# A change to a kernel

A Trainium2 kernel in raw Bass. Each change is traced through the code before it is run; then its result is given, and at the end why.

## The inputs

From the reference program:

~~~python
kernel_name = 'mk_gnn_ffn_d2_gnn_r8_3bb911'
~~~

The reference program's inputs, by name, type and shape:

~~~text
x: float32 [12500, 256]
src: int32 [212500]
dst: int32 [212500]
edge_weight: float32 [212500]
L0_gnn_W1: float32 [256, 64]
L0_gnn_b1: float32 [64]
L0_gnn_W2: float32 [64, 32]
L0_gnn_b2: float32 [32]
L0_gnn_Wd1: float32 [32, 64]
L0_gnn_bd1: float32 [64]
L0_gnn_Wd2: float32 [64, 256]
L0_gnn_bd2: float32 [256]
L0_ffn_sW1: float32 [256, 256]
L0_ffn_sb1: float32 [256]
L0_ffn_sW2: float32 [256, 128]
L0_ffn_sb2: float32 [128]
L0_ffn_sW3: float32 [128, 256]
L0_ffn_sb3: float32 [256]
L0_ffn_eW1: float32 [4, 256, 128]
L0_ffn_eb1: float32 [4, 128]
L0_ffn_eW2: float32 [4, 128, 64]
L0_ffn_eb2: float32 [4, 64]
L0_ffn_eW3: float32 [4, 64, 256]
L0_ffn_eb3: float32 [4, 256]
L0_ffn_gW: float32 [256, 4]
L0_ffn_gb: float32 [4]
L1_gnn_W: float32 [256, 256]
L1_gnn_attn_l: float32 [8, 32]
L1_gnn_attn_r: float32 [8, 32]
L1_ffn_attention_mask: float32 [8, 1, 1, 512]
L1_ffn_wr: float32 [256, 1]
L1_ffn_br: float32 [1]
L1_ffn_w1: float32 [256, 1024]
L1_ffn_b1: float32 [1024]
L1_ffn_w2: float32 [1024, 256]
L1_ffn_b2: float32 [256]
~~~

## The kernel

This version passes the check below. Parts that the changes do not touch are left out, as marked.

~~~python
import numpy as np
import concourse.bass as bass
from concourse import mybir
from contextlib import ExitStack
F32, BF16, I32 = mybir.dt.float32, mybir.dt.bfloat16, mybir.dt.int32
ALU, ACT, AX = mybir.AluOpType, mybir.ActivationFunctionType, mybir.AxisListType
P = 128
N, D = 12500, 256
E = 212500
TILES = -(-E // P)
TB = -(-TILES // P)
GW = 4
WIN = -(-N // P)
GROUPS = -(-WIN // GW)
W = GROUPS * GW
NP = W * P
SECT = 8
UNROLL = 4 * SECT
BLOCKS = -(-(TILES + WIN - 1) // UNROLL)
STEPS = BLOCKS * UNROLL
QUAD = 4
WBITS = 7
assert W <= 1 << WBITS
SLOTS = 1 << WBITS
LANES = 64
# ... lines 26 to 29 left out
CH1, CH2 = 64, 32
HEADS, HD = 8, 32
# ... lines 32 to 39 left out
ds = bass.ds
class Own:
    def __init__(self, eng, sem):
        self.eng, self.sem, self.base, self.k = eng, sem, 0, 0
# ... lines 44 to 46 left out
    def wait(self, back=0):
# ... lines 48 to 53 left out
    def turn(self, start, it, per):
# ... lines 55 to 78 left out
class Phase:
# ... lines 80 to 88 left out
    def sb(self, name, shape, dt=F32):
        return self.stack.enter_context(self.nc.sbuf_tensor(f"{self.name}_{name}", shape, dt))
    def ps(self, name, shape, dt=F32):
        return self.stack.enter_context(self.nc.psum_tensor(f"{self.name}_{name}", shape, dt))
    def sem(self, name):
        self.sems.append(self.nc.alloc_semaphore(f"{self.name}_{name}"))
        return self.sems[-1]
# ... lines 96 to 99 left out
def constants(nc, K):
    with Phase(nc, "const") as ph:
        made, fixed = ph.sem("made"), ph.sem("fixed")
# ... lines 103 to 124 left out
def schedule(nc, K, src, dst, ew):
    with Phase(nc, "sch") as ph:
# ... lines 127 to 147 left out
        iotas, chain = ph.sem("iotas"), ph.sem("chain")
# ... lines 149 to 151 left out
        rel_ready, tp_done, tp_free, key_ready, place_ready, stored, src_turned, src_kept = (
# ... lines 153 to 182 left out
        def _(pool):
# ... lines 184 to 189 left out
            for i in range(SB):
                pool.indirect_dma_start(out=se[:, i, :], out_offset=None, in_=K.etd,
                                        in_offset=bass.IndirectOffsetOnAxis(ap=tcol[:, i:i + 1], axis=0)
# ... lines 193 to 285 left out
def degrees(nc, K):
    U, NB = UNROLL // 2, 2 * BLOCKS
    with Phase(nc, "deg") as ph:
        ew3 = ph.sb("ew3", [P, SP, 3], BF16)
        r = ph.sb("r", [P, SP])
        sel = ph.sb("sel", [P, U, P], BF16)
# ... lines 292 to 299 left out
        pw = ph.ps("pw", [P, W])
        split, chain = ph.sem("split"), ph.sem("chain")
        sel_free, sel_ready, part_free = (ph.sem(x) for x in ("sel_free", "sel_ready", "part_free"))
# ... lines 303 to 388 left out
def rstd_of(nc, K):
    with Phase(nc, f"rstd{nc.next_id()}") as ph:
        eps, eps_ready, rooted, chain = ph.sb("eps", [P, 1]), ph.sem("eps_ready"), ph.sem("rooted"), ph.sem("chain")
# ... lines 392 to 414 left out
def load_x(nc, K, x):
# ... lines 416 to 418 left out
    with Phase(nc, "load") as ph:
        st = ph.sb("st", [P, GW, 8])
        zeroed, chain, passed = ph.sem("zeroed"), ph.sem("chain"), ph.sem("passed")
        loaded = [ph.sem(f"loaded{i}") for i in range(len(pieces) + 1)]
        block = ph.block()
        @block.sync
        def _(sp):
# ... lines 426 to 428 left out
            sp.wait_ge(zeroed, 1)
            sp.dma_start(K.x[0:tail, N // P, :], x[N // P * P:N, :]).then_inc(loaded[-1], 16)
        @block.vector
        def _(dve):
            own = Own(dve, chain)
            own.then(dve.memset(K.x[:, N // P:W, :], 0.0))
            dve.sem_inc(zeroed, 1)
# ... lines 436 to 442 left out
def normal(act, K, xn, g, done):
    for i in range(GW):
        w = g * GW + i
        ins = act.activation(xn[:, i, :], K.x[:, ds(w, 1), :].rearrange("p a c -> p (a c)"), ACT.Identity,
                             bias=K.nmr[:, ds(w, 1)], scale=K.rs[:, ds(w, 1)])
# ... lines 448 to 453 left out
def first_table(nc, K, w1):
    with Phase(nc, "t1") as ph:
# ... lines 456 to 460 left out
        loaded, normed, turned, kept, mm_done, scaled, stored = (
            ph.sem(x) for x in ("loaded", "normed", "turned", "kept", "mm_done", "scaled", "stored"))
# ... lines 463 to 466 left out
            def body(g, h):
                act.wait_ge(turned, g + 1)
                normal(act, K, xn[h], g, normed)
            over_groups(act, body)
        @block.tensor
        def _(pe):
# ... lines 473 to 475 left out
            def body(g, h):
                pe.wait_ge(normed, g + 1)
                pe.wait_ge(kept, g + 1)
                turn_rows(nc, K, xn[h], px[h], turned)
                pe.wait_ge(kept, g + 3)
                pe.wait_ge(scaled, g + 1)
                for i in range(GW):
                    for k in range(2):
                        ins = nc.tensor.matmul(pm[h][:, i, :], xt[h][:, k, i * P:(i + 1) * P], wt[:, k, :],
                                               start=(k == 0), stop=(k == 1))
                ins.then_inc(mm_done, 1)
            over_groups(pe, body)
        @block.vector
        def _(dve):
            def body(g, h):
                dve.wait_ge(turned, g + 3)
                dve.tensor_copy(xt[h][:, :, :], px[h][:, :, :]).then_inc(kept, 1)
                dve.wait_ge(mm_done, g + 1)
                for i in range(GW):
                    w = g * GW + i
                    ins = dve.tensor_scalar(K.acc1[:, ds(w, 1), :].rearrange("p a c -> p (a c)"), pm[h][:, i, :],
                                            K.dis[:, ds(w, 1)], None, ALU.mult)
                ins.then_inc(scaled, 1)
            over_groups(dve, body)
        @block.sync
        def _(sp):
            sp.dma_start(wt[:, :, :], w1.rearrange("(k p) c -> p k c", p=P)).then_inc(loaded, 16)
            sp.wait_ge(scaled, GROUPS + 2)
            sp.dma_start(K.t1.rearrange("(w p) c -> p w c", p=P), K.acc1[:, :, :]).then_inc(stored, 16)
            sp.wait_ge(stored, 16)
# ... lines 506 to 508 left out
            for i in range(QUAD)]
def quad_windows(eng, K, quad):
    return unpack(eng.bass, eng.value_load(K.wpack[0:1, ds(quad, 1)]))
def quad_slots(pe, K, quad):
    word = pe.value_load(K.spack[0:1, ds(quad, 1)], min_val=0, max_val=(1 << WBITS * QUAD) - 1)
    slots = [pe.bass.s_assert_within((word >> (WBITS * i)) & (SLOTS - 1), 0, SLOTS - 1,
# ... lines 515 to 545 stand in the diff
                pool.memset(K.x[:, N // P:W, :], 0.0).then_inc(zeroed, 1)
            with pool.Fori(0, TURNS) as b:
                for j in range(SLOTS // SECT):
                    pool.wait_ge(idx_ready, b * (SLOTS // SECT) + j + 1)
# ... lines 550 to 556 stand in the diff
            if x is not None:
                sp.wait_ge(zeroed, 1)
                for w, n in pieces:
                    sp.dma_start(K.x[:, w:w + n, :], x[w * P:(w + n) * P, :].rearrange("(w p) c -> p w c", p=P)
                                 ).then_inc(x_loaded, 16)
                sp.dma_start(K.x[0:tail, N // P, :], x[N // P * P:N, :]).then_inc(x_loaded, 16)
            sp.sem_inc(arrived, LANES)
            with sp.Fori(0, TURNS) as b:
                for k in range(SLOTS):
                    sp.wait_ge(gathered[k % LANES], b * (16 * SLOTS // LANES) + 16 * (k // LANES + 1))
                    sp.sem_inc(arrived, 1)
            if x is not None:
                sp.wait_ge(x_loaded, 16 * (len(pieces) + 1))
        @block.vector
        def _(dve):
            def select(q, first):
# ... lines 573 to 576 left out
                ins.then_inc(sel_ready, 1)
            dve.sem_inc(added, 1)
            select(0, 0)
            with dve.Fori(0, STEPS // (RING * QUAD)) as b:
                for q in range(RING):
# ... lines 582 to 584 left out
                    dve.wait_ge(mm_done, UNROLL + s + QUAD)
                    for i in range(QUAD):
                        a = acc[:, ds(ws[i], 1), :].rearrange("p a c -> p (a c)")
                        dve.wait_ge(added, s + i + 1)
                        dve.tensor_tensor(a, a, pm[q][:, i, :], ALU.add).then_inc(added, 1)
        @block.tensor
        def _(pe):
            pe.sem_inc(mm_done, UNROLL)
            with pe.Fori(0, STEPS // (RING * QUAD)) as b:
                for q in range(RING):
                    slots, landed = quad_slots(pe, K, b * RING + q)
                    pe.wait_ge(sel_ready, b * RING + q + 1)
                    pe.wait_ge(arrived, landed)
# ... lines 598 to 601 left out
                    ins.then_inc(mm_done, QUAD)
def row_bias(sp, tile, bias, sem):
    sp.dma_start(tile, bias.unsqueeze(0).to_broadcast([P, bias.shape[0]])).then_inc(sem, 16)
# ... lines 605 to 607 left out
        ins = dve.scalar_tensor_tensor(out=u[:, i, :], in0=acc[:, ds(w, 1), :].rearrange("p a c -> p (a c)"),
                                       scalar=K.dis[:, ds(w, 1)], in1=bias, op0=ALU.mult, op1=ALU.add)
    return ins
def second_table(nc, K, b1, w2):
    with Phase(nc, "t2") as ph:
# ... lines 613 to 618 left out
        loaded, summed, relued, turned, kept, mm_done, scaled, stored, passed = (
            ph.sem(x) for x in ("loaded", "summed", "relued", "turned", "kept", "mm_done", "scaled", "stored",
# ... lines 621 to 623 left out
        def _(dve):
            dve.wait_ge(loaded, 32)
            dve.sem_inc(scaled, 2)
            scaled_sums(dve, K, u[0], K.acc1, bt[:, :], 0).then_inc(summed, 1)
            def body(g, h):
                if not (isinstance(g, int) and g == GROUPS - 1):
                    dve.wait_ge(relued, g + 2)
                    scaled_sums(dve, K, u[1 - h], K.acc1, bt[:, :], g + 1).then_inc(summed, 1)
                dve.wait_ge(mm_done, g + 3)
                for i in range(GW):
                    w = g * GW + i
                    ins = dve.tensor_scalar(K.acc2[:, ds(w, 1), :].rearrange("p a c -> p (a c)"), pm[h][:, i, :],
                                            K.dis[:, ds(w, 1)], None, ALU.mult)
                ins.then_inc(scaled, 1)
            over_groups(dve, body)
        @block.scalar
        def _(act):
            act.sem_inc(turned, 2)
            act.sem_inc(mm_done, 2)
            act.sem_inc(relued, 1)
            def body(g, h):
                act.wait_ge(summed, g + 1)
                act.wait_ge(turned, g + 1)
                act.activation(v[h][:, :, :], u[h][:, :, :], ACT.Relu).then_inc(relued, 1)
                act.wait_ge(turned, g + 3)
                act.wait_ge(mm_done, g + 1)
                act.activation(ht[h][:, :], pt[h][:, :], ACT.Copy).then_inc(kept, 1)
# ... lines 651 to 654 left out
            def body(g, h):
                pe.wait_ge(relued, g + 2)
                gate(pe, passed)
                for i in range(GW):
                    ins = nc.tensor.transpose(pt[h][:, i * P:(i + 1) * P], v[h][:, i, :], K.ident[:, :])
                ins.then_inc(turned, 1)
                pe.wait_ge(kept, g + 1)
                pe.wait_ge(scaled, g + 1)
                for i in range(GW):
                    ins = nc.tensor.matmul(pm[h][:, i, :], ht[h][:, i * P:(i + 1) * P], wt[:, :], start=True, stop=True)
                ins.then_inc(mm_done, 1)
# ... lines 666 to 673 left out
def decode(nc, K, b2, wd1, bd1, wd2, bd2):
    ends = lambda g, n: isinstance(g, int) and g + n >= GROUPS
    with Phase(nc, "dec") as ph:
# ... lines 677 to 699 left out
        def _(dve):
            own = Own(dve, chain)
            def scale(g, h):
# ... lines 703 to 712 left out
            def body(g, h):
                own.turn(start, g, 2 * GW + 2)
                if not ends(g, 3):
                    dve.wait_ge(turned, g + 2)
                    scale(g + 3, 1 - h)
                dve.wait_ge(sig_done, g + 3)
                xg = K.x[:, ds(g * GW, GW), :]
                own.then(dve.tensor_tensor(xg, xg, sg[h][:, :, :], ALU.add))
                dve.sem_inc(used, 1)
                stats_of(dve, own, K, st, xg, g * GW, GW, passed)
# ... lines 723 to 739 left out
            def body(g, h):
                if not ends(g, 2):
                    act.wait_ge(d_done, g + 1)
                    latent(g + 2, h)
                if not ends(g, 1):
                    act.wait_ge(o_done, g + 1)
                    hidden(g + 1, 1 - h)
                act.wait_ge(o_done, g + 2)
                act.wait_ge(used, g + 1)
                act.activation(sg[h][:, :, :], po[h][:, :, :], ACT.Sigmoid).then_inc(sig_done, 1)
# ... lines 750 to 752 left out
        def _(pe):
            def turn(g, h):
# ... lines 755 to 766 left out
            def body(g, h):
                if not ends(g, 2):
                    pe.wait_ge(z_kept, g + 2)
                    turn(g + 2, h)
                pe.wait_ge(d_kept, g + 1)
                if not ends(g, 1):
                    pe.wait_ge(z_kept, g + 2)
                    widen(g + 1, 1 - h)
                pe.wait_ge(sig_done, g + 1)
                for i in range(GW):
                    ins = nc.tensor.matmul(po[h][:, i, :], dt[h][:, i * P:(i + 1) * P], w2t[:, :], start=True, stop=True)
                ins.then_inc(o_done, 1)
            over_groups_by_two(pe, body)
MOE_RING = 9
def mixture(nc, K, a):
# ... lines 782 to 784 left out
    BANKS = 3
    assert (2 * R) % BANKS == 0
    with Phase(nc, "moe") as ph:
# ... lines 788 to 846 left out
            def body(g, h):
                sp.wait_ge(added, g + 2)
                sp.dma_start(K.xd[slice_rows(g), :].rearrange("(w p) c -> p w c", p=P), K.x[:, ds(g * GW, GW), :]
                             ).then_inc(spilled, 16)
# ... lines 851 to 855 left out
        def _(pe):
# ... lines 857 to 877 left out
            def body(g, h):
                at = lambda i: ring[(R * h + i) % BANKS]
                def first(m):
# ... lines 881 to 927 left out
        def _(act):
            def normal_row(g, h, i):
                w = g * GW + i
                ins = act.activation(xn[h][:, i, :], K.x[:, ds(w, 1), :].rearrange("p a c -> p (a c)"), ACT.Identity,
                                     bias=K.nmr[:, ds(w, 1)], scale=K.rs[:, ds(w, 1)])
# ... lines 933 to 959 left out
            def body(g, h):
                at = lambda i: ring[(R * h + i) % BANKS]
# ... lines 962 to 984 left out
        def _(dve):
            own = Own(dve, chain)
            tt, X4 = dve.tensor_tensor, [P, GW, NE]
# ... lines 988 to 1036 left out
            def body(g, h):
                own.turn(start, g, PER)
                if not last(g):
                    columns(g + 1, 1 - h)
                    dve.wait_ge(g5_done, g + 1)
                    gates(g + 1)
                for q in range(PAIRS):
                    dve.wait_ge(gb_done, g * PAIRS + q + 1)
                    dve.wait_ge(ring_kept, g * R + BANKS + L1 + 1 + q + 1)
                    tt(e2t[:, q, :], e2[:, q, :], px[:, q, :], ALU.mult).then_inc(e2t_kept, 1)
                dve.wait_ge(out_done, g + 1)
                xg = K.x[:, ds(g * GW, GW), :]
                own.then(dve.tensor_tensor(xg, xg, po[:, :, :], ALU.add))
                dve.sem_inc(added, 1)
                stats_of(dve, own, K, st, xg, g * GW, GW, passed)
                if not last(g):
                    assert own.k == PER, own.k
            over_groups_by_two(dve, body)
            inverse_roots(dve, own, K, settled, rooted)
def project(nc, K, w, al, ar):
    with Phase(nc, "proj") as ph:
        WC, H1 = D + 2 * HEADS, HD + 1
        wt = ph.sb("wt", [P, 2, WC])
        at = ph.sb("at", [P, 2, D])
# ... lines 1061 to 1066 left out
        loaded, normed, turned, kept, mm_done, f_kept, chain, w_ready, a2_kept = (
            ph.sem(x) for x in ("loaded", "normed", "turned", "kept", "mm_done", "f_kept", "chain", "w_ready",
                                "a2_kept"))
        stored = [ph.sem(f"stored{i}") for i in range(2)]
# ... lines 1071 to 1081 left out
            def body(g, h):
                rows = slice_rows(g)
                sp.wait_ge(f_kept, g + 2)
                sp.dma_start(K.ftd[rows, :].rearrange("(w p) c -> p w c", p=P), ft[h][:, :, 0:RW]).then_inc(stored[h], 16)
# ... lines 1086 to 1093 left out
            def body(g, h):
                if not far(g):
                    act.wait_ge(turned, g + 1)
                    normal(act, K, xn[h], g + 2, normed)
                act.wait_ge(mm_done, g + 2)
                act.wait_ge(stored[h], (g - h) * 8 + 16)
                act.wait_ge(a2_kept, g + 1)
                heads = ft[h][:, :, 0:HEADS * H1].rearrange("p w (h d) -> p w h d", d=H1)
                act.activation(heads[:, :, :, 0:HD], pf[:, :, 0:D].rearrange("p w (h d) -> p w h d", d=HD), ACT.Copy)
                act.activation(ft[h][:, :, HEADS * H1:RW + HEADS], pf[:, :, D:WC], ACT.Copy).then_inc(f_kept, 1)
            over_groups_by_two(act, body)
        @block.tensor
        def _(pe):
            pe.sem_inc(kept, 1)
            pe.sem_inc(mm_done, 1)
            def turn(g, h):
# ... lines 1110 to 1115 left out
            def body(g, h):
                if not last(g):
                    turn(g + 1, 1 - h)
                pe.wait_ge(kept, g + 2)
                pe.wait_ge(f_kept, g + 1)
                for i in range(GW):
                    for k in range(2):
                        ins = nc.tensor.matmul(pf[:, i, 0:WC], xt[h][:, k, i * P:(i + 1) * P], wt[:, k, :],
                                               start=(k == 0), stop=(k == 1))
                ins.then_inc(mm_done, 1)
            over_groups_by_two(pe, body)
        @block.vector
        def _(dve):
            own = Own(dve, chain)
            for h in range(2):
                heads = ft[h][:, :, 0:HEADS * H1].rearrange("p w (h d) -> p w h d", d=H1)
                dve.memset(heads[:, :, :, HD], 1.0).then_inc(a2_kept, 1)
# ... lines 1133 to 1143 left out
            def body(g, h):
                if not last(g):
                    dve.wait_ge(mm_done, g + 1)
                    columns(g + 1, 1 - h)
                dve.wait_ge(f_kept, g + 2)
                dve.tensor_copy(K.a2[:, ds(g * GW, GW), :], ft[h][:, :, RW:RW + HEADS]).then_inc(a2_kept, 1)
# ... lines 1150 to 1152 left out
def segment_flags(nc, K):
    with Phase(nc, "flag") as ph:
# ... lines 1155 to 1158 left out
        loaded, chain, made, stored = (ph.sem(x) for x in ("loaded", "chain", "made", "stored"))
        block = ph.block()
        @block.sync
        def _(sp):
# ... lines 1163 to 1167 left out
            sp.wait_ge(made, 1)
            sp.dma_start(K.fld.rearrange("(b p) e -> p b e", p=P), flb[:, :, :]).then_inc(stored, 16)
            for i in range(2):
                sp.dma_start(K.thd[i, :].rearrange("(b p) -> p b", p=P), th[:, i, :]).then_inc(stored, 16)
            sp.wait_ge(stored, 48)
        @block.vector
        def _(dve):
# ... lines 1175 to 1183 left out
            dve.sem_inc(made, 1)
def attention(nc, K):
    SEGS, SECTS = P // HEADS, 6
    NB, NQ, SLOTS = STEPS // SEGS, SEGS // QUAD, SECTS * SECT
    PERIOD, PARTS, LONG = 3, 3, 9
    H1 = HD + 1
    SLOT = SEGS + 1
    WIDTH = HEADS * H1
    TURNS = (NB - 3) // LONG
    assert PERIOD * SEGS == SLOTS and SEGS == 2 * SECT and LONG % PERIOD == 0 and TURNS * LONG + 2 < NB
    with Phase(nc, "att") as ph:
        idx = ph.sb("idx", [P, SLOTS], I32)
        rows = ph.sb("rows", [P, SLOTS, RW])
        sel = ph.sb("sel", [P, SEGS, P])
        bc = ph.sb("bc", [P, SEGS, P], BF16)
        sel_t = ph.sb("sel_t", [P, SEGS, P], BF16)
        a2b = ph.sb("a2b", [P, W, PARTS, HEADS], BF16)
        other = ph.sb("other", [P, PERIOD])
        a1 = ph.sb("a1", [P, SEGS, HEADS])
# ... lines 1203 to 1205 left out
        th = ph.sb("th", [1, 2, HEADS, SLOT])
        rv = ph.sb("rv", [1, 2, HEADS * SLOT + 1])
        ro = ph.sb("ro", [1, 2, HEADS * SLOT + 1])
        rc = ph.sb("rc", [1, 2, SEGS, HEADS])
        cc = ph.sb("cc", [P, 2])
        uv = ph.sb("uv", [P, 2, P + HEADS])
# ... lines 1212 to 1233 stand in the diff
                for i in range(LONG):
                    body(turn, i, True, True)
            for b in range(TURNS * LONG, NB):
                body(b // LONG, b % LONG, b < NB - 1, b < NB - 2)
        block_of = lambda turn, i: turn * LONG + i
        slot = lambda i, s: i % PERIOD * SEGS + s
        @block.sync
        def _(sp):
            def places(n):
                sp.dma_start(bc[:, :, :].rearrange("p s e -> p (s e)"),
                             K.reld[ds(n * (SEGS * P), SEGS * P)].unsqueeze(0).to_broadcast([P, SEGS * P])
                             ).then_inc(bc_loaded, 16)
            def flags(n):
                sp.dma_start(fl[:, :], K.fld[ds(n * SEGS, SEGS), :].unsqueeze(1).to_broadcast([SEGS, HEADS, P + 2])
                             ).then_inc(fl_loaded, 16)
                for d in range(2):
# ... lines 1250 to 1256 stand in the diff
            places(1)
            sp.wait_ge(m_ready, 1)
# ... lines 1259 to 1273 stand in the diff
                pool.wait_ge(idx_ready, turn * SECTS + j + 1)
                pool.sem_inc(taken, 1)
                for k in range(j * SECT, (j + 1) * SECT):
                    pool.indirect_dma_start(out=rows[:, k, :], out_offset=None, in_=K.ftd,
                                            in_offset=bass.IndirectOffsetOnAxis(ap=idx[:, k:k + 1], axis=0)
                                            ).then_inc(gathered[j], 16)
            with pool.Fori(0, STEPS // SLOTS) as turn:
                for j in range(SECTS):
                    section(turn, j)
            for j in range(STEPS % SLOTS // SECT):
                section(STEPS // SLOTS, j)
        @block.scalar
        def _(act):
            def take(section, j):
                act.activation(idx[:, j * SECT:(j + 1) * SECT], K.edges[:, 0, ds(section * SECT, SECT)], ACT.Copy
                               ).then_inc(idx_ready, 1)
            def attention_of(turn, i):
                use, third = divmod(i, PERIOD)
                for k in range(2):
                    j = 2 * third + k
                    act.wait_ge(gathered[j], turn * (LONG // PERIOD * SECT * 16) + (use + 1) * SECT * 16)
                    ins = act.activation(a1[:, k * SECT:(k + 1) * SECT, :],
                                         rows[:, j * SECT:(j + 1) * SECT, HEADS * H1:RW], ACT.Copy)
                ins.then_inc(a1_ready, 1)
            def distances(n):
                act.wait_ge(bc_loaded, n * 16 + 16)
                act.activation(sel_t[:, :, :], bc[:, :, :], ACT.Abs, bias=K.ncol[:, 0:1]).then_inc(apart, 1)
            def columns(n, i):
                act.wait_ge(apart, n + 1)
                act.activation(sel_t[:, :, :], sel_t[:, :, :], ACT.Relu, bias=K.ones[:, 0:1], scale=-1.0
                               ).then_inc(t_ready, 1)
                act.wait_ge(t_ready, n + 1)
                act.activation(other[:, i % PERIOD:i % PERIOD + 1], sel_t[:, 0, 0:1], ACT.Copy, bias=1.0, scale=-1.0).then_inc(o_ready, 1)
            def ends(n):
                act.wait_ge(row_done, n + 1)
                for d in range(2):
                    ins = act.activation(
                        rv[0:1, d, 0:HEADS * SLOT].rearrange("a (h s) -> a s h", s=SLOT)[:, 1 - d:SLOT - d, :],
                        pr[:, d, :].rearrange("a (s h) -> a s h", h=HEADS), ACT.Copy)
                ins.then_inc(row_kept, 1)
            def carries(n):
                act.wait_ge(row_scanned, n + 1)
                act.activation(rc[:, :, :, :],
                               ro[0:1, :, 1:HEADS * SLOT + 1].rearrange("a d (h s) -> a d s h", s=SLOT)[:, :, 0:SEGS, :],
                               ACT.Copy).then_inc(carry_kept, 1)
            def weights(n):
# ... lines 1320 to 1326 stand in the diff
            columns(0, 0)
            attention_of(0, 0)
            ends(0)
            carries(0)
            weights(0)
            act.wait_ge(a_done, 1)
# ... lines 1333 to 1337 left out
            def body(turn, i, more, most):
                b = block_of(turn, i)
                n, m = b + 1, b + 2
                def refill(k):
                    act.wait_ge(mm_done, b * SEGS + (k + 1) * SECT)
                    if not isinstance(turn, int) or 2 * b + k + SECTS < STEPS // SECT:
                        take(b * 2 + (k + SECTS), (2 * i + k) % SECTS)
                if more:
                    weights(n)
                if most:
                    act.wait_ge(a_done, n + 1)
                    distances(m)
                refill(0)
                if most:
                    columns(m, i + 2)
                    attention_of(turn, i + 2)
                    ends(m)
                refill(1)
                if most:
                    carries(m)
            blocks(act, body)
        @block.tensor
        def _(pe):
            mm, turn_ = nc.tensor.matmul, nc.tensor.transpose
            def heads_turned(n):
                pe.wait_ge(a1_ready, n + 1)
                turn_(px, a1[:, :, :].rearrange("p s h -> p (s h)"), K.ident[:, :]).then_inc(x_turned, 1)
            def own_places(n, q):
                at = [a2b[:, ds(w, 1), :, :].rearrange("p a c h -> p (a c h)")
# ... lines 1367 to 1370 left out
            def own_attention(n, at):
                pe.wait_ge(t_ready, n + 1)
                pe.wait_ge(a2_kept, n + 1)
                gate(pe, passed)
                for s in range(SEGS):
                    ins = mm(pa[:, s * PARTS * HEADS:(s + 1) * PARTS * HEADS], sel_t[:, s, :], at[s], start=True,
                             stop=True)
                ins.then_inc(a_done, 1)
# ... lines 1379 to 1382 left out
            def carries_turned(n):
                pe.wait_ge(carry_kept, n + 1)
                for d in range(2):
                    ins = mm(pc[:, d:d + 1], rc[0:1, d, :, :].rearrange("a s h -> a (s h)"), K.ones[0:1, 0:1],
                             start=True, stop=True)
                ins.then_inc(col_done, 1)
            def maxima_turned(n):
                pe.wait_ge(m_ready, n + 1)
# ... lines 1391 to 1402 stand in the diff
                    mm(pm[k][:, 0:WIDTH], sel[:, s, :], rows[:, slot(i, s), 0:WIDTH],
                       start=True, stop=True).then_inc(mm_done, 1)
            pe.wait_ge(split, 1)
            for n in range(2):
                heads_turned(n)
                ends_turned(n)
                own_attention(n, [a for q in range(NQ) for a in own_places(n, q)])
# ... lines 1410 to 1412 left out
            def body(turn, i, more, most):
                b = block_of(turn, i)
                n, m = b + 1, b + 2
                at = []
                sums(b, i, 0, 0, 2)
                if more:
                    pe.wait_ge(c_kept, b + 2)
                factor(b)
                if more:
                    maxima_turned(n)
                sums(b, i, 0, 2, QUAD)
                if most:
                    at += own_places(m, 0) + own_places(m, 1)
                sums(b, i, 1)
                if most:
                    at += own_places(m, 2)
                sums(b, i, 2)
                if most:
                    at += own_places(m, 3)
                    heads_turned(m)
                sums(b, i, 3, 0, 2)
                if most:
                    ends_turned(m)
                sums(b, i, 3, 2, QUAD)
                if most:
                    own_attention(m, at)
                    carries_turned(m)
            blocks(pe, body)
        @block.vector
        def _(dve):
            own = Own(dve, chain)
            tt, scan = dve.tensor_tensor, dve.tensor_tensor_scan
# ... lines 1445 to 1447 left out
            dve.sem_inc(set_up, 1)
            dve.sem_inc(added, QUAD)
            for c in range(PARTS):
                own.then(dve.tensor_copy(a2b[:, :, c, :], K.a2[:, :, :]))
                if c < PARTS - 1:
# ... lines 1453 to 1464 stand in the diff
                dve.wait_ge(x_turned, n + 1)
                own.then(scan(my[:, :], fl[:, 0:P], px, NEG, ALU.add, ALU.max))
                scan(mx[:, ::-1], fl[:, P:0:-1], my[:, ::-1], NEG, ALU.add, ALU.max).then_inc(local_done, 1)
            def along(n):
                dve.wait_ge(th_loaded, n * 32 + 32)
# ... lines 1470 to 1478 left out
                own.did(dve.tensor_copy(by_head(rv[0:1, 0, 0:width])[:, :, 0], by_head(ro[0:1, 0, 1:width + 1])[:, :, SEGS]))
            def joined(n):
                dve.wait_ge(a_done, n + 1)
                own.then(dve.tensor_reduce(a2[:, :].rearrange("p (s h) -> p s h", h=HEADS),
                                           pa.rearrange("p (s c h) -> p s h c", c=PARTS, h=HEADS), AX.X, ALU.add))
                dve.sem_inc(a2_kept, 1)
            def crossing(n):
                dve.wait_ge(col_done, n + 1)
                own.then(dve.tensor_copy(cc[:, :], pc))
                dve.sem_inc(c_kept, 1)
# ... lines 1489 to 1491 left out
            def exponents(n):
                dve.wait_ge(m_turned, n + 1)
                own.wait()
                flat = a1[:, :, :].rearrange("p s h -> p (s h)")
                first, e = slice(0, HEADS), slice(P, P + HEADS)
# ... lines 1497 to 1504 left out
                tt(df[:, :], uv[:, 0, :], uv[:, 1, :], ALU.subtract).then_inc(d_ready, 1)
            def weigh(b, i, q):
                if q == 0:
                    dve.wait_ge(p_ready, b + 1)
# ... lines 1509 to 1511 left out
                tt(r, r, p.unsqueeze(3).to_broadcast([P, QUAD, HEADS, H1]), ALU.mult).then_inc(weighed, 1)
            flat_acc = K.acc[:, :, :, :].rearrange("p w h d -> p (w h d)")
            def places(b, q):
                ws = quad_windows(dve, K, b * NQ + q)
                at = [flat_acc[:, ds(w * WIDTH, WIDTH)] for w in ws]
# ... lines 1517 to 1521 left out
                return at, counts
            def rescale(b, i, where):
                at, order = where
                a = at[0].rearrange("p (h d) -> p h d", d=H1)
                dve.wait_ge(o_ready, b + 1)
                dve.wait_ge(f_done, b + 1)
                dve.wait_ge(added, order[0])
                own.then(dve.scalar_tensor_tensor(out=a, in0=pf.unsqueeze(2).to_broadcast([P, HEADS, H1]),
                                                  scalar=other[:, i % PERIOD:i % PERIOD + 1], in1=a, op0=ALU.add, op1=ALU.mult))
            def add(b, q, where, k0=0, k1=QUAD):
                at, order = where
                for k in range(k0, k1):
                    dve.wait_ge(added, order[k])
                    if k % 2 == 0:
                        dve.wait_ge(mm_done, order[k] - (QUAD - 2))
                    tt(at[k], at[k], pm[k][:, 0:WIDTH], ALU.add).then_inc(added, 1)
# ... lines 1538 to 1545 stand in the diff
            crossing(0)
            whole(0)
            exponents(0)
            for q in range(NQ - 1):
                weigh(0, 0, q)
            local(1)
# ... lines 1552 to 1555 left out
            def body(turn, i, more, most):
                b = block_of(turn, i)
                n, m = b + 1, b + 2
                own.turn(start, b, PER)
                if not more:
                    own.base -= AHEAD
                weigh(b, i, 3)
                where = places(b, 0)
                if more:
# ... lines 1565 to 1572 stand in the diff
                where = places(b, 1)
                add(b, 1, where)
# ... lines 1575 to 1582 stand in the diff
                if more:
                    weigh(n, i + 1, 1)
                where = places(b, 3)
                if most:
                    along(m)
                add(b, 3, where)
                if most:
                    joined(m)
                    crossing(m)
# ... lines 1592 to 1598 stand in the diff
    far = lambda g: isinstance(g, int) and g >= GROUPS - 2
    with Phase(nc, "elu") as ph:
        wrt, brt = ph.sb("wrt", [P, D]), ph.sb("brt", [P, 1])
        xg, o, m, xv, bs = ([ph.sb(f"{x}{i}", [P, GW, D]) for i in range(2)] for x in ("xg", "o", "m", "xv", "bs"))
        xr = [ph.sb(f"xr{i}", [P, GW, RN]) for i in range(2)]
        st = [ph.sb(f"st{i}", [P, GW, 8]) for i in range(2)]
# ... lines 1605 to 1608 left out
        weights_in = ph.sem("weights_in")
        loaded, rows_out, base_out = ([ph.sem(f"{x}{i}") for i in range(2)] for x in ("loaded", "rows_out", "base_out"))
        chain, passed, low_ready, exped, used, settled, rooted, scaled, normed, based, weighted = (
            ph.sem(x) for x in ("chain", "passed", "low_ready", "exped", "used", "settled", "rooted", "scaled", "normed",
# ... lines 1613 to 1615 left out
        def _(sp):
# ... lines 1617 to 1619 left out
            sp.dma_start(wrt[:, :], wr.rearrange("c a -> a c").to_broadcast([P, D])).then_inc(weights_in, 16)
            sp.dma_start(brt[:, :], br.unsqueeze(0).to_broadcast([P, 1])).then_inc(weights_in, 16)
# ... lines 1622 to 1625 left out
            def body(g, h):
                if not far(g):
                    sp.wait_ge(used, g + 1)
                    fetch(g + 2, h)
                sp.wait_ge(based, g + 3)
                if last(g):
                    first = g * GW * P
                    whole = (N - first) // P
                    rest = N - first - whole * P
                    sp.dma_start(out[first:first + whole * P, :].rearrange("(w p) c -> p w c", p=P),
                                 bs[h][:, 0:whole, :]).then_inc(base_out[h], 16)
                    sp.dma_start(out[N - rest:N, :], bs[h][0:rest, whole, :]).then_inc(base_out[h], 16)
                else:
                    sp.dma_start(out[slice_rows(g), :].rearrange("(w p) c -> p w c", p=P), bs[h][:, :, :]
                                 ).then_inc(base_out[h], 16)
                sp.wait_ge(weighted, g + 1)
                sp.dma_start(K.xnd[slice_rows(g), :].rearrange("(w p) c -> p w c", p=P), xr[h][:, :, :]
                             ).then_inc(rows_out[h], 16)
# ... lines 1644 to 1695 left out
            def body(g, h):
                own.turn(QUOTIENTS - WEIGHTS, g, PER)
                if isinstance(g, int) and g == 0:
                    own.base, own.k = QUOTIENTS, 0
                rows_of(g, h)
                if not last(g):
                    quotients(g + 1, 1 - h)
                if not (isinstance(g, int) and g == 0):
                    weights_of(g - 1, 1 - h)
                scales(g, h)
# ... lines 1706 to 1708 left out
        def _(act):
            act.wait_ge(low_ready, 1)
            act.activation(m[0][:, :, :], m[0][:, :, :], ACT.Exp).then_inc(exped, 1)
            def body(g, h):
                act.wait_ge(settled, g + 1)
                act.activation(rs[h][:, :], st[h][:, :, 7], ACT.Sqrt, bias=K.eps[:, 0:1]).then_inc(rooted, 1)
                if not last(g):
                    act.wait_ge(low_ready, g + 2)
                    act.activation(m[1 - h][:, :, :], m[1 - h][:, :, :], ACT.Exp).then_inc(exped, 1)
                act.wait_ge(scaled, g + 1)
                act.wait_ge(rows_out[h], (g - h) * 8 + 16)
                for i in range(GW):
                    ins = act.activation(xr[h][:, i, 0:D], xv[h][:, i, :], ACT.Identity, bias=nm[h][:, i:i + 1],
                                         scale=rs[h][:, i:i + 1])
                ins.then_inc(normed, 1)
# ... lines 1724 to 1727 left out
            def body(g, h):
                pool.wait_ge(normed, g + 1)
                pool.wait_ge(base_out[h], (g - h) * 8 + 16)
                pool.tensor_tensor(bs[h][:, :, :], xv[h][:, :, :], xr[h][:, :, 0:D], ALU.add).then_inc(based, 1)
            over_groups_after_first(pool, body)
def choose(nc, K):
    BITS, STEP = 16, 2
    TRIED = (1 << STEP) - 1
    with Phase(nc, "top") as ph:
        kb, sg, half = (ph.sb(x, [P, W], I32) for x in ("kb", "sg", "half"))
        up, low = ph.sb("up", [P, W]), ph.sb("low", [P, W])
        hits = ph.sb("hits", [P, TRIED, W])
        hit, sure, tie, rank, ones = (ph.sb(x, [P, W]) for x in ("hit", "sure", "tie", "rank", "ones"))
# ... lines 1741 to 1752 left out
        chain, counted, total, lower_ready, parts_ready, rows_named = (
            ph.sem(x) for x in ("chain", "counted", "total", "lower_ready", "parts_ready", "rows_named"))
# ... lines 1755 to 1781 left out
        def _(dve):
            own = Own(dve, chain)
            ts, tt = dve.tensor_scalar, dve.tensor_tensor
# ... lines 1785 to 1863 left out
def feed_forward(nc, K, w1, b1, w2, b2, out):
# ... lines 1865 to 1869 left out
    with Phase(nc, "ffn") as ph:
# ... lines 1871 to 1879 left out
        py = ph.ps("py", [P, GW, D])
        rows_fetched = [ph.sem(f"rows_fetched{g}") for g in range(SETS)]
        base_fetched = [ph.sem(f"base_fetched{g}") for g in range(SETS)]
        loaded, turned, xt_kept, h_done, h_kept, y_done, y_used, y_ready, stored, chain = (
# ... lines 1884 to 1893 left out
        def _(pool):
# ... lines 1895 to 1904 left out
            for g in range(SETS):
                pool.wait_ge(y_ready, g + 1)
                for t in tiles(g):
                    n = rows_in(t)
                    pool.indirect_dma_start(out=out, out_offset=named(t, n), in_=bs[0:n, t, :], in_offset=None
                                            ).then_inc(stored, 16)
            pool.wait_ge(stored, 16 * PICKED)
# ... lines 1912 to 1922 left out
        def _(pe):
            def turn(g):
# ... lines 1925 to 1976 left out
def build(nc, a, out, until=None, dump=None):
    K = Kept()
    with ExitStack() as stack:
        stack.enter_context(nc.allow_non_contiguous_dma(reason="biases over partitions, a few hundred elements"))
        def sb(name, shape, dt=F32):
            return stack.enter_context(nc.sbuf_tensor(name, shape, dt))
        def dram(name, shape, dt=F32):
            return nc.dram_tensor(name, shape, dt, kind="Internal").ap()
        K.etd = dram("edge_tiles", [TB * P, 3 * P])
        K.keyd = dram("keys", [P + SP * P + P])
        K.t1 = dram("table1", [NP, CH1])
        K.t2 = dram("table2", [NP, CH2])
        K.xd = dram("x_spilled", [NP, D])
        K.xnd = dram("x_normal", [NP, RN])
# ... lines 1991 to 1996 stand in the diff
        K.eps = sb("eps", [P, 1])
        K.real, K.ncol = sb("real", [P, W]), sb("ncol", [P, 1])
        K.iotaw = K.iota[:, 0:W]
        K.edges = sb("edges", [P, 2, SP])
        K.wpack = sb("wpack", [1, SP // QUAD], I32)
        K.wcol = sb("wcol", [P, SB])
        K.dis = sb("dis", [P, W])
        K.a2 = sb("a2", [P, W, HEADS])
        K.mv, K.rs, K.nmr = sb("mv", [P, W, 2]), sb("rs", [P, W]), sb("nmr", [P, W])
        constants(nc, K)
        with ExitStack() as stack2:
            K.ew = stack2.enter_context(nc.sbuf_tensor("edge_w", [P, SP], F32))
            K.spack, K.landed = (stack2.enter_context(nc.sbuf_tensor(n, [1, SP // QUAD], I32))
                                 for n in ("slots_packed", "landed"))
            K.srct = stack2.enter_context(nc.sbuf_tensor("sources", [P, TB * P], F32))
            schedule(nc, K, a["src"], a["dst"], a["edge_weight"])
            segment_flags(nc, K)
            degrees(nc, K)
            K.acc2 = stack2.enter_context(nc.sbuf_tensor("acc2", [P, W, CH2], F32))
            with nc.sbuf_tensor("acc1", [P, W, CH1], F32) as acc1:
                K.acc1 = acc1
                with nc.sbuf_tensor("x_first", [P, W, D], F32) as rows:
# ... lines 2019 to 2025 stand in the diff
            K.x = stack2.enter_context(nc.sbuf_tensor("x_rows", [P, W, D], F32))
            graph_sum(nc, K, "conv2", K.t2, K.acc2, CH2, a["x"])
            if until == "conv2":
                return dump(nc, K)
            decode(nc, K, a["L0_gnn_b2"], a["L0_gnn_Wd1"], a["L0_gnn_bd1"], a["L0_gnn_Wd2"], a["L0_gnn_bd2"])
# ... lines 2031 to 2038 left out
        K.wv, K.picked = sb("wv", [P, W]), sb("picked", [P, PICKED], I32)
        with nc.sbuf_tensor("sums", [P, W, HEADS, HD + 1], F32) as acc:
            K.acc = acc
# ... lines 2042 to 2057 left out
~~~

## The check

Each version is built for the chip and then run in the instruction-level simulator with its race detector on. The run must end, and the outputs must be finite and agree with the reference within bounds. A version can fail by a data race, a semaphore race, a deadlock, NaN or inf, wrong values, a read of memory that it has not written, or a refusal by the build. The simulator fills memory that was never written with NaN and refuses most reads of bytes that still belong to an earlier tile. The race detector takes semaphore waits and drains, with what follows from them, as order. Queue order serves between TensorE's matmuls and transposes, except in the row-tile case below; on another engine it does not order a compute instruction's write after an earlier compute instruction's read, whatever the distance. It also counts as data races, when nothing orders them, two engines on one PSUM bank and 32-partition quadrant, reads included; two matmuls from different row tiles of one tiling mode into one bank and quadrant; and two Pool instructions in which different Q7 cores both read or both write the same 16 partitions, the cores being counted from each operand's start partition. A wait on an engine's compute instruction covers its earlier compute instructions. Most reads of SBUF or PSUM bytes last written under another tensor's name are refused, padding included.

## Change 1, to the kernel above

~~~diff
--- before.py
+++ after.py
@@ -515,31 +515,56 @@
                                      skip_runtime_bounds_check_because="seven bits of the word")
              for i in range(QUAD)]
     return slots, pe.value_load(K.landed[0:1, ds(quad, 1)], min_val=LANES + 1, max_val=LANES + TB * P)
-def graph_sum(nc, K, name, table, acc, C, x=None):
+def graph_sum(nc, K, name, table, acc, C, x=None, keep=False):
     RING = 4
     TURNS = TB * P // SLOTS
+    AHEAD = 4 * SECT
     LAG = SLOTS - (WIN - 1) - SECT
     PIECE = 16
     pieces = [(w, min(PIECE, N // P - w)) for w in range(0, N // P, PIECE)]
     tail = N - N // P * P
     with Phase(nc, name) as ph:
-        idx = ph.sb("idx", [P, SLOTS], I32)
+        idx = ph.sb("idx", [P, AHEAD], I32)
         rows = ph.sb("rows", [P, SLOTS, C])
+        hot = ph.sb("hot", [P, 2, SECT, P]) if keep else None
         sel = ph.sb("sel", [P, RING * QUAD, P])
         pm = [ph.ps(f"pm{i}", [P, QUAD, C]) for i in range(RING)]
         gathered = [ph.sem(f"gathered{k}") for k in range(LANES)]
-        idx_ready, taken, sel_ready, mm_done, added, arrived, zeroed, x_loaded = (
-            ph.sem(x_) for x_ in ("idx_ready", "taken", "sel_ready", "mm_done", "added", "arrived", "zeroed", "x_loaded"))
+        idx_ready, taken, sel_ready, mm_done, added, arrived, zeroed, x_loaded, apart, made, stored = (
+            ph.sem(x_) for x_ in ("idx_ready", "taken", "sel_ready", "mm_done", "added", "arrived", "zeroed", "x_loaded",
+                                  "apart", "made", "stored"))
         block = ph.block()
         @block.scalar
         def _(act):
-            with act.Fori(0, TURNS) as b:
-                for j in range(SLOTS // SECT):
-                    t = b * SLOTS + j * SECT
+            def ones_of(b, j):
+                first, half, section = b * AHEAD + j * SECT, j % 2, b * (AHEAD // SECT) + j
+                act.wait_ge(stored, section * 16 + 16)
+                for k in range(SECT):
+                    ins = act.activation(hot[:, half, k, :], K.iota[:, :], ACT.Abs,
+                                         bias=K.edges[:, 1, ds(first + k, 1)], scale=-1.0)
+                ins.then_inc(apart, 1)
+                act.wait_ge(apart, section + 1)
+                act.activation(hot[:, half, :, :], hot[:, half, :, :], ACT.Relu, bias=K.ones[:, 0:1], scale=-1.0
+                               ).then_inc(made, 1)
+                act.wait_ge(made, section + 1)
+                act.dma_start(K.seld[ds(section * 2, 2)].rearrange("q p f -> p q f"),
+                              hot[:, half, :, :].rearrange("p (q i) n -> p q (i n)", i=QUAD)).then_inc(stored, 16)
+            if keep:
+                act.sem_inc(stored, 32)
+            with act.Fori(0, TB * P // AHEAD) as b:
+                for j in range(AHEAD // SECT):
+                    t = b * AHEAD + j * SECT
                     act.wait_ge(mm_done, t + (UNROLL - LAG + 1))
-                    act.wait_ge(arrived, t + SECT)
+                    act.wait_ge(arrived, t + (SECT + LANES - AHEAD))
                     act.activation(idx[:, j * SECT:(j + 1) * SECT], K.srct[:, ds(t, SECT)], ACT.Copy
                                    ).then_inc(idx_ready, 1)
+                    if keep:
+                        ones_of(b, j)
+            if keep:
+                for b in range(TB * P // AHEAD, STEPS // AHEAD):
+                    for j in range(AHEAD // SECT):
+                        ones_of(b, j)
+                act.wait_ge(stored, 32 + STEPS // SECT * 16)
         @block.gpsimd
         def _(pool):
             if x is not None:
@@ -550,7 +575,8 @@
                     pool.sem_inc(taken, 1)
                     for k in range(j * SECT, (j + 1) * SECT):
                         pool.indirect_dma_start(out=rows[:, k, :], out_offset=None, in_=table,
-                                                in_offset=bass.IndirectOffsetOnAxis(ap=idx[:, k:k + 1], axis=0)
+                                                in_offset=bass.IndirectOffsetOnAxis(
+                                                    ap=idx[:, k % AHEAD:k % AHEAD + 1], axis=0)
                                                 ).then_inc(gathered[k % LANES], 16)
         @block.sync
         def _(sp):
@@ -1212,22 +1238,22 @@
         df = ph.sb("df", [P, P + HEADS])
         pe_row = ph.sb("pe_row", [1, HEADS])
         pm = [ph.ps(f"pm{i}", [P, 512]) for i in range(QUAD)]
-        pwi = ph.ps("pwi", [P, 2, P])
-        pw, count = pwi[:, 0, :], pwi[:, 1, :]
+        pw = ph.ps("pw", [P, P])[:, :]
         pxr = ph.ps("pxr", [P, 3, P])
         px, pr = pxr[:, 0, :], pxr[0:1, 1:3, :]
         pma = ph.ps("pma", [P, 4, P])
         pmx, pa = pma[:, 0, :], pma[:, 1:4, :].rearrange("p a b -> p (a b)")
         pcf = ph.ps("pcf", [P, 2 + HEADS])
         pc, pf = pcf[:, 0:2], pcf[:, 2:2 + HEADS]
+        sel_loaded = [ph.sem(f"sel_loaded{q}") for q in range(NQ)]
         gathered = [ph.sem(f"gathered{k}") for k in range(SECTS)]
-        (idx_ready, taken, sel_ready, weighed, mm_done, added, bc_loaded, apart, t_ready, o_ready, a_done, a1_ready,
+        (idx_ready, taken, weighed, mm_done, added, bc_loaded, apart, t_ready, o_ready, a_done, a1_ready,
          x_turned, fl_loaded, th_loaded, local_done, row_done, row_kept, row_scanned, carry_kept, col_done, m_ready,
-         m_turned, d_ready, p_ready, f_done, chain, passed, set_up, split, counted, c_kept, a2_kept) = (
+         m_turned, d_ready, p_ready, f_done, chain, passed, set_up, split, c_kept, a2_kept) = (
             ph.sem(x) for x in (
-                "idx_ready taken sel_ready weighed mm_done added bc_loaded apart t_ready o_ready a_done a1_ready "
+                "idx_ready taken weighed mm_done added bc_loaded apart t_ready o_ready a_done a1_ready "
                 "x_turned fl_loaded th_loaded local_done row_done row_kept row_scanned carry_kept col_done m_ready "
-                "m_turned d_ready p_ready f_done chain passed set_up split counted c_kept a2_kept").split())
+                "m_turned d_ready p_ready f_done chain passed set_up split c_kept a2_kept").split())
         block = ph.block()
         def blocks(eng, body):
             with eng.Fori(0, TURNS) as turn:
@@ -1250,7 +1276,12 @@
                     sp.dma_start(th[0:1, d, :, 1 - d:SLOT - d],
                                  K.thd[d:d + 1, ds(n * SEGS, SEGS)].unsqueeze(1).to_broadcast([1, HEADS, SEGS])
                                  ).then_inc(th_loaded, 16)
+            def selections(n, q):
+                sp.dma_start(sel[:, q * QUAD:(q + 1) * QUAD, :].rearrange("p i n -> p (i n)"),
+                             K.seld[ds(n * NQ + q, 1)].rearrange("a p f -> p (a f)")).then_inc(sel_loaded[q], 16)
             places(0)
+            for q in range(NQ):
+                selections(0, q)
             sp.wait_ge(set_up, 1)
             flags(0)
             sp.wait_ge(t_ready, 1)
@@ -1259,15 +1290,21 @@
             flags(1)
             sp.wait_ge(t_ready, 2)
             places(2)
-            def body(turn, i, more, most):
-                b = block_of(turn, i)
+            def body(b, more, most, further):
                 if most:
                     sp.wait_ge(m_ready, b + 2)
                     flags(b + 2)
-                    if not isinstance(b, int) or b + 3 < NB:
+                for q in range(NQ):
+                    if q == 2 and further:
                         sp.wait_ge(t_ready, b + 3)
                         places(b + 3)
-            blocks(sp, body)
+                    if more:
+                        sp.wait_ge(mm_done, b * SEGS + (q + 1) * QUAD)
+                        selections(b + 1, q)
+            with sp.Fori(0, NB - 3) as b:
+                body(b, True, True, True)
+            for b in range(NB - 3, NB):
+                body(b, b < NB - 1, b < NB - 2, False)
         @block.gpsimd
         def _(pool):
             def section(turn, j):
@@ -1320,7 +1357,6 @@
                 act.wait_ge(d_ready, n + 1)
                 act.activation(pe_row[:, :], df[0:1, P:P + HEADS], ACT.Exp)
                 act.activation(pw, df[:, 0:P], ACT.Exp).then_inc(p_ready, 1)
-            act.activation(count, K.iota[:, :], ACT.Copy).then_inc(counted, 1)
             for j in range(SECTS):
                 take(j, j)
             distances(0)
@@ -1391,12 +1427,11 @@
                 turn_(pmx, mx[:, :], K.ident[:, :]).then_inc(m_turned, 1)
             def factor(n):
                 pe.wait_ge(p_ready, n + 1)
-                pe.wait_ge(sel_ready, n * NQ + 1)
                 mm(pf, sel[0:1, 0, :], pe_row[:, :], start=True, stop=True).then_inc(f_done, 1)
             def sums(b, i, q, k0=0, k1=QUAD):
                 if k0 == 0:
                     pe.wait_ge(weighed, b * NQ + q + 1)
-                    pe.wait_ge(sel_ready, b * NQ + q + 1)
+                    pe.wait_ge(sel_loaded[q], b * 16 + 16)
                 for k in range(k0, k1):
                     s = q * QUAD + k
                     pe.wait_ge(added, b * SEGS + s + 1)
@@ -1453,12 +1488,6 @@
                     own.then(tt(K.a2[:, :, :], K.a2[:, :, :], a2b[:, :, c, :], ALU.subtract))
             dve.sem_inc(split, 1)
             dve.sem_inc(a2_kept, 1)
-            dve.wait_ge(counted, 1)
-            def hots(n, q):
-                s, at = n * SEGS + q * QUAD, q * QUAD
-                tt(sel[:, at:at + QUAD, :], count.unsqueeze(1).to_broadcast([P, QUAD, P]),
-                   K.edges[:, 1, ds(s, QUAD)].unsqueeze(2).to_broadcast([P, QUAD, P]), ALU.is_equal
-                   ).then_inc(sel_ready, 1)
             def local(n):
                 dve.wait_ge(fl_loaded, n * 16 + 16)
                 own.wait()
@@ -1538,8 +1567,6 @@
             AHEAD = 1 + 3 + 1 + 1
             PER = AHEAD + 1 + 6 + 1
             own.did(dve.memset(K.acc[:, :, :, :], 0.0))
-            hots(0, 0)
-            hots(0, 1)
             local(0)
             along(0)
             joined(0)
@@ -1565,8 +1592,6 @@
                     whole(n)
                 rescale(b, i, where)
                 add(b, 0, where, 0, 2)
-                hots(b, 2)
-                hots(b, 3)
                 if more:
                     exponents(n)
                 add(b, 0, where, 2, QUAD)
@@ -1575,8 +1600,6 @@
                 if more:
                     weigh(n, i + 1, 0)
                 where = places(b, 2)
-                if more:
-                    hots(n, 0)
                 add(b, 2, where)
                 if most:
                     local(m)
@@ -1592,7 +1615,6 @@
                     assert own.k == PER
                 if more:
                     weigh(n, i + 1, 2)
-                    hots(n, 1)
             blocks(dve, body)
 def attended(nc, K, wr, br, out):
     last = lambda g: isinstance(g, int) and g == GROUPS - 1
@@ -1991,6 +2013,7 @@
         K.ftd = dram("ft_rows", [NP, RW])
         K.fld = dram("flags", [SP, P + 2], BF16)
         K.thd = dram("crossings", [2, SP])
+        K.seld = dram("selections", [STEPS // QUAD, P, QUAD * P])
         K.reld = dram("places", [SP * P], BF16)
         K.ident, K.ones, K.iota = sb("ident", [P, P]), sb("ones", [P, P]), sb("iota", [P, P])
         K.onesb, K.iotab = sb("onesb", [P, P], BF16), sb("iotab", [P, P], BF16)
@@ -2019,7 +2042,7 @@
                     K.x = rows
                     load_x(nc, K, a["x"])
                     first_table(nc, K, a["L0_gnn_W1"])
-                graph_sum(nc, K, "conv1", K.t1, K.acc1, CH1)
+                graph_sum(nc, K, "conv1", K.t1, K.acc1, CH1, keep=True)
                 if until == "conv1":
                     return dump(nc, K)
                 second_table(nc, K, a["L0_gnn_b1"], a["L0_gnn_W2"])
~~~

### Trace

**Step 1. Hunks in order.**
- `graph_sum`: gains `keep` and `AHEAD = 32`. `idx` shrinks from 128 to 32 columns. New `hot [P,2,8,128]` and semaphores `apart`, `made`, `stored`. The scalar engine gets `ones_of`, which writes `K.seld` by DMA, and the `arrived` threshold changes.
- Pool gather: offset column becomes `k % AHEAD`.
- `attention` allocations: `count` leaves PSUM, `pw` gets its own tensor, `sel_loaded[q]` is added, `sel_ready` and `counted` go.
- `sync`: `selections(n, q)` loads `sel`; the loop now runs `NB - 3` turns plus three.
- `scalar`: the `count` copy is dropped.
- `tensor`: `factor` loses its wait on `sel_ready`; `sums` waits on `sel_loaded[q]`.
- `vector`: every `hots` call is dropped.
- `build`: `K.seld [440, 128, 512]`; conv1 passes `keep=True`.

**Step 2. Constants.** TILES = 1661, TB = 13, WIN = 98, STEPS = 55·32 = 1760, TB·P = 1664, LAG = 128 − 97 − 8 = 23. In attention NB = 110 and NQ = 4.

**Step 3. Is an `idx` column rewritten while a gather still needs it?** Section t overwrites the columns of gathers t−32..t−25. The wait is `arrived >= t + (8 + 64 - 32)` = t+40. `arrived` starts at 64 and rises in gather order, so t+40 means that gathers below t−24 have landed. At t = 32 the threshold 72 means gathers 0..7. The last section, t = 1656, needs 1696, so gathers 0..1631, and its columns held 1624..1631. This is exact. It also covers lane reuse, because gather t+7 shares a lane with t−57, below t−24.

**Step 4. Can that wait stall?** At section t the gathers below t have been handed to Pool, so those below t−24 can land. `mm_done >= t + 10` is unchanged and needs steps through about t−23, whose tiles are already issued. Pool waits for `idx_ready` up to 208; the act loop makes 52·4 = 208. No cycle appears.

**Step 5. `ones_of`, values and index range.** `ACT.Abs` with scale −1 and bias edge gives |edge − iota|, and `Relu` of 1 − that gives the one-hot for integer values. `apart` and `made` are waited on at section+1 between producer and consumer, so both same-engine dependencies and the DMA read have semaphores. Sections run 0..207 in the loop and 208..219 in the tail (b = 52, 53, 54). `ds(section*2, 2)` ends at 440, the size of `seld`. Rows `(q i)` match QUAD = 4.

**Step 6. Does `stored` really say that the half of `hot` is free?** The lines are `act.sem_inc(stored, 32)`, then in section s `act.wait_ge(stored, section * 16 + 16)`, and each section's DMA does `.then_inc(stored, 16)`. Halves alternate, since four sections per turn keep section parity equal to `j % 2`. Section s must therefore know that DMA s−2 is finished.
- s = 0: threshold 16, value 32. Passes.
- s = 1: threshold 32, value at least 32. Passes without DMA 0, so DMA 1 is issued while DMA 0 may be in flight.
- s = 2: threshold 48. DMAs 0 and 1 have both been issued and each can add 16, up to 64. The value 48 can come from DMA 1 alone or from a mixture, with DMA 0 unfinished.
- s = 100: threshold 1616. Section 99 waited for 1600, which by intended counting proves only DMAs 0..97. DMAs 98 and 99 can be open together, and either can supply the last 16.
- s = 219: threshold 3520, with DMAs 217 and 218 in the same position.

**Step 7. Does something else order DMA s−2 before DMA s−1 or before the wait?** Between the issues stand waits on `mm_done`, `arrived`, `apart` and `made`. None follows from a store into `K.seld`. Both DMAs are issued from the scalar queue, but the Trainium skill's DMA page states that completion is not FIFO per issuing engine, and that two in-flight DMAs sharing one semaphore can satisfy a wait meant for the first. Queue order therefore does not close this. The printed code elsewhere keeps such pairs apart: `project` has `stored[h]` with thresholds `(g - h) * 8 + 16`, and `attended` has `rows_out[h]` and `base_out[h]`. The suspicion stands: a wait that different increments can meet. Its consequence is that `Abs` of section 2 may overwrite `hot[:, 0]` while DMA 0 reads it.

**Step 8. The final wait.** `32 + 220 * 16` = 3552 counts everything, so `K.seld` is complete before attention reads it.

**Step 9. Is `sel` in attention loaded before use and not overwritten early?** `selections(b+1, q)` waits `mm_done >= 16b + 4(q+1)`, which covers the quad's four matmuls. `factor(b)` reads `sel[0:1, 0, :]` after `sums(b, i, 0, 0, 2)`, which has waited for `sel_loaded[0] >= 16b + 16`; it precedes the third matmul, so `mm_done` 16b+4 also covers its read. Each `sel_loaded[q]` has one DMA open at a time, because the next needs matmuls that waited on the previous load.

**Step 10. Does the new `sync` order deadlock?** At b the queue waits for matmuls 16b+4 and 16b+8, then `t_ready` b+3. The scalar side makes that after `refill(0)`, which needs 16b+8. The matmuls of quads 0 and 1 need no transfer issued behind these waits. `places` reaches 109 at b = 106, and `flags` reaches 109 at b = 107. This closes.

**Step 11. Removed pieces and space.** With `count` gone, `pw` is written by `act.activation(pw, ...)` only, and 512 bytes fit its bank. `hots` took no step of `own`, so PER is unaffected. In conv1 `hot` adds 8 KiB while `x_first` (100 KiB) is already released, and conv2 has no `hot`.

**Step 12. Weighing.** Capacities, indices and the attention hand-over hold. The fault met first is the wait on the single `stored` semaphore, from section 2 of conv1, where two DMAs may be in flight. The ambiguity exists on every schedule in which DMA 0 has no proven end before DMA 1 starts, and no printed line gives that proof. The overwrite of `hot` is a consequence of that wait, so the expected report is a semaphore race.

Verdict before the run: it fails with a semaphore race (chance of passing: 8 in 100).

### Result

The version failed with a semaphore race.

~~~text
SemaphoreRace: Activation (I-23397) waits for semaphore $174 conv1_stored >= 48, which can be met by Activation (I-2236) (incremented it to 48) and also by Activation (I-2322) (incremented it to 64): on hardware the wait may pass after either.
~~~

## Trying a fix

Step 6 found it: `conv1_stored >= 48` is section 2's wait, and the increments to 48 and 64 (I-2236, I-2322) fit the two open stores of sections 0 and 1. The repair here counts each half of `hot` separately; waiting for both stores in every section would serialize them.

~~~diff
--- before.py
+++ after.py
@@ -531,7 +531,8 @@
         pm = [ph.ps(f"pm{i}", [P, QUAD, C]) for i in range(RING)]
         gathered = [ph.sem(f"gathered{k}") for k in range(LANES)]
-        idx_ready, taken, sel_ready, mm_done, added, arrived, zeroed, x_loaded, apart, made, stored = (
+        stored = [ph.sem(f"stored{i}") for i in range(2)]
+        idx_ready, taken, sel_ready, mm_done, added, arrived, zeroed, x_loaded, apart, made = (
             ph.sem(x_) for x_ in ("idx_ready", "taken", "sel_ready", "mm_done", "added", "arrived", "zeroed", "x_loaded",
-                                  "apart", "made", "stored"))
+                                  "apart", "made"))
         block = ph.block()
         @block.scalar
@@ -539,5 +540,5 @@
             def ones_of(b, j):
                 first, half, section = b * AHEAD + j * SECT, j % 2, b * (AHEAD // SECT) + j
-                act.wait_ge(stored, section * 16 + 16)
+                act.wait_ge(stored[half], (section - half) * 8 + 16)
                 for k in range(SECT):
                     ins = act.activation(hot[:, half, k, :], K.iota[:, :], ACT.Abs,
@@ -549,7 +550,8 @@
                 act.wait_ge(made, section + 1)
                 act.dma_start(K.seld[ds(section * 2, 2)].rearrange("q p f -> p q f"),
-                              hot[:, half, :, :].rearrange("p (q i) n -> p q (i n)", i=QUAD)).then_inc(stored, 16)
+                              hot[:, half, :, :].rearrange("p (q i) n -> p q (i n)", i=QUAD)).then_inc(stored[half], 16)
             if keep:
-                act.sem_inc(stored, 32)
+                for h in range(2):
+                    act.sem_inc(stored[h], 16)
             with act.Fori(0, TB * P // AHEAD) as b:
                 for j in range(AHEAD // SECT):
@@ -565,5 +567,6 @@
                     for j in range(AHEAD // SECT):
                         ones_of(b, j)
-                act.wait_ge(stored, 32 + STEPS // SECT * 16)
+                for h in range(2):
+                    act.wait_ge(stored[h], 16 + STEPS // SECT * 8)
         @block.gpsimd
         def _(pool):
~~~

Section s now waits on its own half's semaphore for the initial 16 plus every earlier store of that half, and its own store is issued after that wait. Each half makes 110 stores, so both end at 16 + 110·16 = 1776, the final threshold. One more semaphore is taken, beside 64 lanes and ten others. The main risk is a second fault in the attention hand-over, hidden because conv1 stopped first; its counts held when recounted. Chance of passing: 86 in 100.

The patched version passed the check.

The run confirms that per-half counting clears the reported race and that the attention hand-over passes with it; the patched version was not run on a chip. The patch cures the fault, adds no order beyond the reuse it guards, and keeps two stores in flight and the whole change, for one more semaphore. "beside 64 lanes and ten others" miscounts: the failing version had 64 lanes and eleven others. No other printed place needs mending.

## Why change 1 failed

The deciding rule is on the DMA page of the Trainium skill: completion is not FIFO per issuing engine, and two DMAs in flight on one semaphore can fill each other's count. Before the change these lines had no store to guard: `hots` built `sel` on the vector engine, ordered by `sel_ready`.

A chip can be harmed: a store could still be reading the half being rewritten and put wrong selections in `K.seld`.

The trace in hindsight. The verdict was right. Step 6 decided it, by running the thresholds for the first sections, and step 7 closed the escape through issue order with the DMA page's completion rule.

The recount bears out the later thresholds: 1616 = 32 + 99·16 at section 100, 3520 = 32 + 218·16 at section 219, and 3552 in step 8.

The patched version keeps the `idx` thresholds, the `seld` indexing and the attention hand-over of steps 3 to 5 and 9 to 11, so its pass supports those closures in the check. It settles nothing about the chip. The overwrite of `hot` named in step 7 is a consequence that the message does not report.

To carry over. When a wait guards the reuse of a buffer that a DMA reads or writes, take its threshold and count every DMA that can already be issued on that semaphore. If more can be issued than the threshold needs, and the extra ones are not ordered after the completion of the DMAs that the wait means to count, the wait does not prove that the older DMA is done, even when one engine issues them all.
